# A change to a kernel

A Trainium2 kernel in raw Bass. Each change is traced through the code before it is run; then its result is given, and at the end why.

## The inputs

From the reference program:

~~~python
kernel_name = 'mk_conv_preact_d1_conv_nhwc512_r2_c3d0ce'
_drawn_inputs = setup_inputs
def setup_inputs(seed: int=0):
    np.random.seed(seed)
    _w = jnp.asarray
    def _rec_inputs():
        import jax
        import jax.numpy as jnp
        _gk = jax.random.key(seed)
        x = -0.0003957 + 1 * jax.random.normal(jax.random.fold_in(_gk, 1), (8, 56, 56, 256), jnp.float32)
        return x
    x = _rec_inputs()
    def _L0_conv_setup():
        import jax, jax.numpy as jnp
        import numpy as np
        DIM = 256
        HEADS = 8
        HEAD_DIM = DIM // HEADS
        N_WIN = 7
        TOPK = 4
        SCALE = DIM ** (-0.5)
        def _grid2seq(t, rs):
            B, C, H, W = t.shape
            rh, rw = (H // rs[0], W // rs[1])
            t = t.reshape(B, HEADS, HEAD_DIM, rh, rs[0], rw, rs[1])
            t = t.transpose(0, 1, 3, 5, 4, 6, 2)
            return (t.reshape(B, HEADS, rh * rw, rs[0] * rs[1], HEAD_DIM), rh, rw)
        def _seq2grid(t, rh, rw, rs):
            B, m, nreg, _, d = t.shape
            t = t.reshape(B, m, rh, rw, rs[0], rs[1], d)
            t = t.transpose(0, 1, 6, 2, 4, 3, 5)
            return t.reshape(B, m * d, rh * rs[0], rw * rs[1])
        key = jax.random.key(seed)
        ks = jax.random.split(key, 7)
        B, H, W = (8, 56, 56)
        x = jax.random.normal(ks[0], (B, H, W, DIM), dtype=jnp.float32)
        qkv_w = jax.random.normal(ks[1], (3 * DIM, DIM), dtype=jnp.float32) * DIM ** (-0.5)
        qkv_b = jnp.zeros((3 * DIM,), dtype=jnp.float32)
        lepe_w = jax.random.normal(ks[2], (DIM, 1, 3, 3), dtype=jnp.float32) * 0.1
        lepe_b = jnp.zeros((DIM,), dtype=jnp.float32)
        out_w = jax.random.normal(ks[3], (DIM, DIM), dtype=jnp.float32) * DIM ** (-0.5)
        out_b = jnp.zeros((DIM,), dtype=jnp.float32)
        return {'x': x, 'qkv_w': qkv_w, 'qkv_b': qkv_b, 'lepe_w': lepe_w, 'lepe_b': lepe_b, 'out_w': out_w, 'out_b': out_b}
    _L0_conv_all = _L0_conv_setup()
    _L0_conv_in = {k: v for k, v in _L0_conv_all.items() if k in ('qkv_w', 'qkv_b', 'lepe_w', 'lepe_b', 'out_w', 'out_b')}
    del _L0_conv_all
    return {'x': x, 'L0_conv_qkv_w': _L0_conv_in['qkv_w'], 'L0_conv_qkv_b': _L0_conv_in['qkv_b'], 'L0_conv_lepe_w': _L0_conv_in['lepe_w'], 'L0_conv_lepe_b': _L0_conv_in['lepe_b'], 'L0_conv_out_w': _L0_conv_in['out_w'], 'L0_conv_out_b': _L0_conv_in['out_b']}
def setup_inputs(seed=0):
    import zlib
    import numpy as np
    out = dict(_drawn_inputs(seed))
    spreads = {'L0_conv_qkv_b': (0.0, 0.1), 'L0_conv_lepe_b': (0.0, 0.1), 'L0_conv_out_b': (0.0, 0.1)}
    factors = {}
    for name, (base, spread) in spreads.items():
        noise = np.random.default_rng([zlib.crc32(name.encode()), seed]).standard_normal(out[name].shape)
        drawn = base * np.exp(spread * noise) if base else spread * noise
        out[name] = jnp.asarray(drawn.astype(out[name].dtype))
    for name, factor in factors.items():
        out[name] = (out[name] * factor).astype(out[name].dtype)
    return out
~~~

## The kernel

This version passes the check below. Lines that stand in the diff are not repeated here, as marked.

~~~python
from contextlib import ExitStack
import concourse.bass as bass
# ... lines 3 to 8 stand in the diff
P = 128
NB, H, W, C = 8, 56, 56, 256
HEADS, HD = 8, 32
NWIN, TOPK = 7, 4
RS = H // NWIN
RT = RS * RS
NREG = NWIN * NWIN
ROW = RS * W
TOK = H * W
KC = C // P
HG = P // HD
PAIRS = HEADS // 2
KEYS = TOPK * RT
CH = KEYS // P
TT = 2 * W
NT = ROW // TT
PADW = W + 2
GROUP = C // 32
# ... lines 27 to 32 stand in the diff
    x_img = x.rearrange("(b r) (j p) c -> b p (r j) c", b=NB, p=TT)
    with ExitStack() as ctx:
        def sb(name, shape, dt=F32):
            return ctx.enter_context(nc.sbuf_tensor(name, shape, dt))
        def sem(name):
            return ctx.enter_context(nc.semaphore(name))
        wqkv = sb("wqkv", [P, KC, 3 * C])
        wout = sb("wout", [P, KC, C])
        bqkv = sb("bqkv", [P, 3 * KC])
        bq_scaled = sb("bq_scaled", [P, KC])
        bout = sb("bout", [TT, C])
        taps = sb("taps", [P, KC, TAPS])
        btap = sb("btap", [P, KC])
        ident = sb("ident", [P, P])
        group = sb("group", [P, P])
        x_tok = sb("x_tok", [P, NWIN * NT * C])
        x_in = x_tok[0:TT, :].rearrange("p (t c) -> p t c", c=C)
        v_pad = x_tok[:, 0:KC * PADW * PADW].rearrange("p (k r c) -> p k r c", k=KC, r=PADW)
        xn = sb("xn", [P, KC, TOK])
        k_all = sb("k_all", [P, KC, TOK])
        v_tok = sb("v_tok", [RT, NREG, C])
        lepe = sb("lepe", [P, KC, TOK])
        q_blocks = sb("q_blocks", [P, KC, NWIN, HG, RT])
        o_row = sb("o_row", [P, KC, ROW])
        resid = sb("resid", [TT, NT, C])
        o_stage = sb("o_stage", [TT, NT, C])
        probs = sb("probs", [P, PAIRS, KEYS])
        v_row = probs[:, :, :].rearrange("p a b -> p (a b)")[:, 0:KC * ROW].rearrange("p (k t) -> p k t", k=KC)
        probs_t = sb("probs_t", [P, CH, HEADS * RT])
        k_sel = sb("k_sel", [P, 2, KC, KEYS])
        v_sel = sb("v_sel", [P, 2, CH, C])
        neg_max = sb("neg_max", [P, PAIRS])
        denom = sb("denom", [P, PAIRS])
        rdenom = sb("rdenom", [P, PAIRS])
        stats = sb("stats", [P, KC, NWIN, 6])
        mv = sb("mv", [P, KC, 2])
        dev = sb("dev", [P, KC])
        var2 = sb("var2", [P, KC])
        rstd = sb("rstd", [P, KC])
        neg_half = sb("neg_half", [P, KC])
        shift = sb("shift", [P, KC])
        x_sum = sb("x_sum", [P, KC, NREG])
        qk_mean = sb("qk_mean", [P, 2 * KC, NREG])
# ... lines 76 to 84 stand in the diff
        setup_done, zeros_done = sem("setup_done"), sem("zeros_done")
        x_turned, x_evac, stats_done, mean_done, mean_taken, var_done = map(
            sem, ("x_turned", "x_evac", "stats_done", "mean_done", "mean_taken", "var_done"))
        var_ready, scale_ready, row_normed, region_sums = map(sem, ("var_ready", "scale_ready", "row_normed", "region_sums"))
        var_eps, rstd_ready = sem("var_eps"), sem("rstd_ready")
        v_proj, k_proj, v_evac, k_evac, v_turned, v_tok_evac, pad_clear, pad_evac = map(
            sem, ("v_proj", "k_proj", "v_evac", "k_evac", "v_turned", "v_tok_evac", "pad_clear", "pad_evac"))
        means_proj, means_evac, affinity_done, top_done, lepe_done = map(
            sem, ("means_proj", "means_evac", "affinity_done", "top_done", "lepe_done"))
        q_proj, q_evac_act, q_evac_dve = sem("q_proj"), sem("q_evac_act"), sem("q_evac_dve")
        k_sel_done, scores_done, max_done, exp_done, probs_done = map(
            sem, ("k_sel_done", "scores_done", "max_done", "exp_done", "probs_done"))
        probs_turned, probs_t_evac, attn_done, o_row_done, out_proj, out_evac, resid_ready = map(
            sem, ("probs_turned", "probs_t_evac", "attn_done", "o_row_done", "out_proj", "out_evac", "resid_ready"))
        def by_region(flat):
            return flat.rearrange("p (g r c) -> p r g c", g=NWIN, r=RS)
        def by_image(flat):
            return flat.rearrange("p (r g c) -> p r g c", r=RS, g=NWIN)
        def q_block(s, k, h):
# ... lines 104 to 110 stand in the diff
        block = ctx.enter_context(nc.Block())
        @block.sync
        def _(sp):
            sp.dma_start(x_in, x_img[0]).then_inc(x_in_done, 16)
            sp.dma_start(ident[:], ident_d).then_inc(weights_in, 16)
            sp.dma_start(group[:], group_d).then_inc(weights_in, 16)
            sp.dma_start(wqkv[:], w_qkv.rearrange("(k p) o -> p k o", p=P)).then_inc(weights_in, 16)
            sp.dma_start(bqkv[:], b_qkv).then_inc(weights_in, 16)
            sp.dma_start(taps[:], w_tap).then_inc(weights_in, 16)
# ... lines 120 to 147 stand in the diff
                    sp.dma_start(x_in, x_img[b + 1]).then_inc(x_in_done, 16)
                with sp.Fori(1, NWIN) as rr:
                    store_row(b * NWIN + rr - 1)
                    regions(b, rr)
                store_row(b * NWIN + NWIN - 1)
# ... lines 153 to 159 stand in the diff
            pool.memset(q_blocks[:, :, :, :, :], 0.0).then_inc(zeros_done, 1)
            def add_bias(g):
                pool.wait_ge(resid_in, 16 * (g + 1))
                pool.tensor_tensor(resid[:], resid[:], bout[:, :].unsqueeze(1).to_broadcast([TT, NT, C]),
                                   ALU.add).then_inc(resid_ready, 1)
            def regions(b, rr):
# ... lines 166 to 180 stand in the diff
                pool.wait_ge(var_eps, b + 1)
                pool.tensor_tensor(rstd[:], var2[:], neg_half[:], ALU.pow).then_inc(rstd_ready, 1)
                wait_alone(pool, x_turned, KC * NWIN * (b + 1))
# ... lines 184 to 230 stand in the diff
                        n = KC * t + k
                        act.wait_ge(x_turned, KC * NWIN * b + n + 1)
                        act.copy(xn[:, k, ROW * t:ROW * (t + 1)], bank[n % 4][:, 0:ROW]).then_inc(x_evac, 1)
                act.wait_ge(scale_ready, b + 1)
                with act.Fori(0, NWIN) as rr:
                    g = b * NWIN + rr
# ... lines 237 to 244 stand in the diff
                                       bias=bqkv[:, 2 * KC + k:2 * KC + k + 1]).then_inc(v_evac, 1)
                    for k in range(KC):
                        act.wait_ge(k_proj, KC * g + k + 1)
# ... lines 248 to 254 stand in the diff
                act.wait_ge(means_proj, b + 1)
# ... lines 256 to 263 stand in the diff
            def settle(ins, base):
                own[0] += 1
                ins.then_inc(dve_self, 1)
                wait_alone(dve, dve_self, base + own[0])
            dve.wait_ge(weights_in, 16 * N_WEIGHTS)
# ... lines 269 to 276 stand in the diff
                for t in range(TAPS):
                    for k in range(KC):
                        src = v_pad[:, k, bass.ds(rr * RS + t // 3, RS), t % 3:t % 3 + W]
                        if t == 0:
                            ins = dve.tensor_scalar(o[k], src, taps[:, k, 0:1], btap[:, k:k + 1], ALU.mult, ALU.add)
                        else:
                            dve.wait_ge(dve_self, base + KC * (t - 1) + k + 1)
                            ins = dve.scalar_tensor_tensor(o[k], src, taps[:, k, t:t + 1], o[k], ALU.mult, ALU.add)
                        if t < TAPS - 1:
                            ins.then_inc(dve_self, 1)
                        elif k == KC - 1:
                            ins.then_inc(lepe_done, 1)
            def sums_row(b, rr):
                dve.wait_ge(row_normed, KC * (b * NWIN + rr + 1))
                for k in range(KC):
                    ins = dve.tensor_reduce(
# ... lines 293 to 351 stand in the diff
                own[0] = 0
                base = b * PER_IMAGE
                for k in range(KC):
                    last = dve.bn_aggr(mv[:, k, :], stats[:, k, :, :])
                last.then_inc(mean_done, 1)
                dve.wait_ge(mean_taken, b + 1)
                settle(dve.tensor_tensor(dev[:], mv[:, :, 0], bank[4][:, 0:KC], ALU.subtract), base)
                settle(dve.tensor_tensor(dev[:], dev[:], dev[:], ALU.mult), base)
                dve.tensor_tensor(var2[:], dev[:], mv[:, :, 1], ALU.add).then_inc(var_done, 1)
                dve.wait_ge(var_ready, b + 1)
                dve.tensor_scalar(var2[:], bank[5][:, 0:KC], EPS, None, ALU.add).then_inc(var_eps, 1)
                dve.wait_ge(rstd_ready, b + 1)
                dve.scalar_tensor_tensor(shift[:], bank[4][:, 0:KC], -1.0, rstd[:], ALU.mult,
                                         ALU.mult).then_inc(scale_ready, 1)
                sums_row(b, 0)
# ... lines 367 to 384 stand in the diff
            pe.wait_ge(zeros_done, 2)
            def project(dst, col, rr, done):
                for k in range(KC):
# ... lines 388 to 454 stand in the diff
                        last.then_inc(x_turned, 1)
                pe.wait_ge(mean_done, b + 1)
                pe.matmul(bank[4][:, 0:KC], group[:], mv[:, :, 0], start=True, stop=True).then_inc(mean_taken, 1)
# ... lines 458 to 475 stand in the diff
                            last = pe.transpose(bank[4 + reg // 2][0:RT, at:at + P],
                                                v_row[:, k, RT * reg:RT * (reg + 1)], ident[:])
# ... lines 478 to 499 stand in the diff
    from concourse.bass_utils import run_bass_kernel_spmd as run
    def chunked(a):
        a = np.asarray(a)
        return np.ascontiguousarray(np.moveaxis(a.reshape(-1, P, *a.shape[1:]), 0, 1))
    arrays = {
        "x": np.ascontiguousarray(np.asarray(x).reshape(NB * NWIN, ROW, C)),
        "w_qkv": np.ascontiguousarray(np.asarray(L0_conv_qkv_w).T),
        "w_out": np.ascontiguousarray(np.asarray(L0_conv_out_w).T),
        "b_qkv": chunked(L0_conv_qkv_b),
        "b_out": np.ascontiguousarray(np.broadcast_to(np.asarray(L0_conv_out_b), (TT, C))),
        "w_tap": chunked(np.asarray(L0_conv_lepe_w).reshape(C, TAPS)),
        "b_tap": chunked(L0_conv_lepe_b),
        "ident": np.eye(P, dtype=np.float32),
        "group": np.kron(np.eye(P // GROUP), np.full((GROUP, GROUP), 1.0 / GROUP)).astype(np.float32),
    }
    nc = bacc.Bacc("TRN2", target_bir_lowering=False, num_devices=1)
    args = [nc.dram_tensor(f"{n}_dram", list(a.shape), F32, kind="ExternalInput").ap() for n, a in arrays.items()]
    out = nc.dram_tensor("out_dram", [NB * NWIN, ROW, C], F32, kind="ExternalOutput").ap()
    attention_kernel(nc, *args, out)
    r = run(nc, [{f"{n}_dram": a for n, a in arrays.items()}], core_ids=[0])
    return r.results[0]["out_dram"].reshape(NB, H, W, C)
~~~

## The check

Each version is built for the chip and then run in the instruction-level simulator with its race detector on. The run must end, and the outputs must be finite and agree with the reference within bounds. A version can fail by a data race, a semaphore race, a deadlock, NaN or inf, wrong values, a read of memory that it has not written, or a refusal by the build. The simulator fills memory that was never written with NaN and refuses most reads of bytes that still belong to an earlier tile.

## Change 1, to the kernel above

~~~diff
--- before.py
+++ after.py
@@ -3,6 +3,7 @@
 from concourse import mybir
 F32 = mybir.dt.float32
 U32 = mybir.dt.uint32
+I32 = mybir.dt.int32
 ALU = mybir.AluOpType
 ACT = mybir.ActivationFunctionType
 AX = mybir.AxisListType
@@ -27,6 +28,9 @@
 EPS = 1e-5
 SCALE = C ** -0.5
 TAPS = 9
+IDX_BITS = 6
+BY_DMA = 3
+START = 1
 def attention_kernel(nc, x, w_qkv, w_out, b_qkv, b_out, w_tap, b_tap, ident_d, group_d, out):
     x_rows = x.rearrange("g (j p) c -> g p j c", p=TT)
     out_rows = out.rearrange("g (j p) c -> g p j c", p=TT)
@@ -76,9 +80,11 @@
         affinity = sb("affinity", [NREG, NREG])
         top = sb("top", [NREG, 8])
         top_idx = sb("top_idx", [NREG, 8], U32)
-        idx_row = sb("idx_row", [1, NREG * TOPK], U32)
+        packed_idx = sb("packed_idx", [NREG, TOPK], I32)
+        idx_row = sb("idx_row", [1, NREG], I32)
         bank = [ctx.enter_context(nc.psum_tensor(f"bank{i}", [P, 512], F32)) for i in range(8)]
         weights_in, x_in_done, idx_in = sem("weights_in"), sem("x_in_done"), sem("idx_in")
+        v_sel_done = sem("v_sel_done")
         v_sel_in = [sem("v_sel_in0"), sem("v_sel_in1")]
         resid_in, out_stored = sem("resid_in"), sem("out_stored")
         dve_self = sem("dve_self")
@@ -104,7 +110,13 @@
             return q_blocks[s, k, :, h, :].rearrange("p g (r c) -> p r g c", r=RS)
         def slot_uses(g, rc):
             return g * (4 if rc % 2 == 0 else 3) + rc // 2 + 1
+        q_bank = [bank[7], bank[3]]
         N_WEIGHTS = 8
+        def chosen(eng, rr, rc):
+            word = eng.value_load(idx_row[0:1, bass.ds(rr * NWIN + rc, 1)])
+            return [nc.s_assert_within((word >> (IDX_BITS * j)) & (2 ** IDX_BITS - 1), 0, NREG - 1,
+                                       skip_runtime_bounds_check_because="max_index gives one of the 49 regions")
+                    for j in range(TOPK)]
         def wait_alone(eng, semaphore, value):
             eng.wait_ge(semaphore, value)
             eng.wait_ge(weights_in, 16 * N_WEIGHTS)
@@ -120,28 +132,28 @@
             sp.dma_start(btap[:], b_tap).then_inc(weights_in, 16)
             sp.dma_start(wout[:], w_out.rearrange("(k p) o -> p k o", p=P)).then_inc(weights_in, 16)
             sp.dma_start(bout[:], b_out).then_inc(weights_in, 16)
+            sp.sem_inc(out_stored, START)
             def store_row(g):
-                sp.wait_ge(out_evac, 2 * g + 2)
+                sp.wait_ge(out_evac, START + 2 * g + 2)
                 sp.dma_start(out_rows[g], o_stage[:]).then_inc(out_stored, 16)
             def regions(b, rr):
                 g = b * NWIN + rr
                 for rc in range(NWIN):
                     r = g * NWIN + rc
-                    wait_alone(sp, attn_done, r - 1 if rc else r)
-                    for j in range(TOPK):
-                        reg = sp.value_load(idx_row[0:1, bass.ds((rr * NWIN + rc) * TOPK + j, 1)],
-                                            min_val=0, max_val=NREG - 1)
+                    reg = chosen(sp, rr, rc)
+                    wait_alone(sp, attn_done, START + (r - 1 if rc else r))
+                    for j in range(BY_DMA):
                         half = RT * (j % 2)
                         sp.dma_start(v_sel[half:half + RT, rc % 2, j // 2, :],
-                                     v_tok[:, bass.ds(reg, 1), :]).then_inc(v_sel_in[rc % 2], 16)
+                                     v_tok[:, bass.ds(reg[j], 1), :]).then_inc(v_sel_in[rc % 2], 16)
                     if rc == 2:
-                        sp.wait_ge(out_evac, 2 * g)
+                        sp.wait_ge(out_evac, START + 2 * g)
                         sp.dma_start(resid[:], x_rows[g]).then_inc(resid_in, 16)
             def image(b, last):
                 sp.wait_ge(top_done, b + 1)
-                sp.dma_start(idx_row[:], top_idx[:, 0:TOPK]).then_inc(idx_in, 16)
+                sp.dma_start(idx_row[:], packed_idx[:, 0:1]).then_inc(idx_in, 16)
                 wait_alone(sp, idx_in, 16 * (b + 1))
-                wait_alone(sp, v_tok_evac, 4 * NWIN * (b + 1))
+                wait_alone(sp, v_tok_evac, START + 4 * NWIN * (b + 1))
                 regions(b, 0)
                 if not last:
                     sp.wait_ge(lepe_done, NWIN * (b + 1))
@@ -153,7 +165,7 @@
             with sp.Fori(0, NB - 1) as b:
                 image(b, False)
             image(NB - 1, True)
-            sp.wait_ge(out_stored, 16 * NB * NWIN)
+            sp.wait_ge(out_stored, START + 16 * NB * NWIN)
         @block.gpsimd
         def _(pool):
             pool.memset(neg_half[:], -0.5).then_inc(zeros_done, 1)
@@ -166,15 +178,20 @@
                 g = b * NWIN + rr
                 for rc in range(NWIN):
                     r = g * NWIN + rc
-                    pool.wait_ge(scores_done, PAIRS * (r - 1) if rc else PAIRS * r)
+                    reg = chosen(pool, rr, rc)
+                    pool.wait_ge(scores_done, START + PAIRS * (r - 1 if rc else r))
                     for j in range(TOPK):
-                        reg = pool.value_load(idx_row[0:1, bass.ds((rr * NWIN + rc) * TOPK + j, 1)],
-                                              min_val=0, max_val=NREG - 1)
                         last = pool.tensor_copy(k_sel[:, rc % 2, :, RT * j:RT * (j + 1)],
-                                                k_all[:, :, bass.ds(reg * RT, RT)])
+                                                k_all[:, :, bass.ds(reg[j] * RT, RT)])
                     last.then_inc(k_sel_done, 1)
+                    pool.wait_ge(attn_done, START + (r - 1 if rc else r))
+                    pool.tensor_copy(v_sel[RT:2 * RT, rc % 2, 1, :],
+                                     v_tok[:, bass.ds(reg[BY_DMA], 1), :].rearrange("p n c -> p (n c)")
+                                     ).then_inc(v_sel_done, 1)
                     if rc == 4:
                         add_bias(g)
+            for s in (pad_evac,):
+                pool.sem_inc(s, START)
             pool.wait_ge(weights_in, 16 * N_WEIGHTS)
             with pool.Fori(0, NB) as b:
                 pool.wait_ge(zeros_done, 2)
@@ -184,47 +201,56 @@
                 pool.memset(v_pad[:, :, 0:PADW:PADW - 1, :], 0.0).then_inc(pad_clear, 1)
                 pool.memset(v_pad[:, :, 1:PADW - 1, 0:PADW:PADW - 1], 0.0).then_inc(pad_clear, 1)
                 with pool.Fori(0, NWIN) as rr:
-                    pool.wait_ge(v_evac, KC * (b * NWIN + rr + 1))
+                    pool.wait_ge(v_evac, START + KC * (b * NWIN + rr + 1))
                     for k in range(KC):
                         last = pool.tensor_copy(
                             v_pad[:, k, bass.ds(rr * RS + 1, RS), 1:1 + W].rearrange("p r (g c) -> p r g c", g=NWIN),
                             by_region(v_row[:, k, :]))
                     last.then_inc(pad_evac, 1)
                 pool.wait_ge(idx_in, 16 * (b + 1))
-                wait_alone(pool, k_evac, KC * NWIN * (b + 1))
+                wait_alone(pool, k_evac, START + KC * NWIN * (b + 1))
                 with pool.Fori(0, NWIN) as rr:
                     regions(b, rr)
         @block.scalar
         def _(act):
             act.wait_ge(weights_in, 16 * N_WEIGHTS)
             act.wait_ge(setup_done, 1)
-            def q_blocks_evac(g):
-                act.wait_ge(q_proj, 2 * g + 1)
-                for h in range(HG):
+            for s in (x_evac, v_evac, k_evac, v_tok_evac, probs_t_evac):
+                act.sem_inc(s, START)
+            def q_evac(g, k, heads):
+                act.wait_ge(q_proj, KC * g + k + 1)
+                for h in heads:
                     s = slice(HD * h, HD * (h + 1))
-                    last = act.activation(q_block(s, 0, h), by_image(bank[0][s, 0:ROW]), ACT.Identity,
-                                          bias=bq_scaled[s, 0:1], scale=SCALE)
+                    last = act.activation(q_block(s, k, h), by_image(q_bank[k][s, 0:ROW]), ACT.Identity,
+                                          bias=bq_scaled[s, k:k + 1], scale=SCALE)
                 last.then_inc(q_evac_act, 1)
-            def probs_t_out(r):
-                for c in range(CH):
-                    act.wait_ge(probs_turned, CH * r + c + 1)
-                    if c == 0:
-                        act.wait_ge(attn_done, r)
-                    act.copy(probs_t[:, c, :], bank[4 + c][:, :]).then_inc(probs_t_evac, 1)
-            def exps(r):
+            def probs_t_out(r, k):
+                act.wait_ge(probs_turned, KC * r + k + 1)
+                if k == 0:
+                    act.wait_ge(attn_done, START + r)
+                act.copy(probs_t[:, k, :], bank[4 + k][:, :]).then_inc(probs_t_evac, 1)
+            def exp(r, p):
+                act.wait_ge(max_done, PAIRS * r + p + 1)
+                act.activation(probs[:, p, :], bank[p][:, 0:KEYS], ACT.Exp, bias=neg_max[:, p:p + 1],
+                               accum_out=denom[:, p:p + 1]).then_inc(exp_done, 1)
+            def regions(b, rr, last):
+                g = b * NWIN + rr
                 for p in range(PAIRS):
-                    act.wait_ge(max_done, PAIRS * r + p + 1)
-                    if p == 0:
-                        act.wait_ge(probs_turned, CH * r)
-                    act.activation(probs[:, p, :], bank[p][:, 0:KEYS], ACT.Exp, bias=neg_max[:, p:p + 1],
-                                   accum_out=denom[:, p:p + 1]).then_inc(exp_done, 1)
-            def regions(b, rr):
-                g = b * NWIN + rr
-                q_blocks_evac(g)
-                for rc in range(NWIN):
+                    exp(g * NWIN, p)
+                for rc in range(NWIN - 1):
                     r = g * NWIN + rc
-                    exps(r)
-                    probs_t_out(r)
+                    exp(r + 1, 0)
+                    exp(r + 1, 1)
+                    probs_t_out(r, 0)
+                    exp(r + 1, 2)
+                    probs_t_out(r, 1)
+                    exp(r + 1, 3)
+                if not last:
+                    q_evac(g + 1, 0, range(HG))
+                for k in range(KC):
+                    probs_t_out(g * NWIN + NWIN - 1, k)
+                if not last:
+                    q_evac(g + 1, 1, range(HG // 2))
             with act.Fori(0, NB) as b:
                 for t in range(NWIN):
                     for k in range(KC):
@@ -237,8 +263,8 @@
                     for k in range(KC):
                         act.activation(xn[:, k, bass.ds(rr * ROW, ROW)], xn[:, k, bass.ds(rr * ROW, ROW)], ACT.Identity,
                                        bias=shift[:, k:k + 1], scale=rstd[:, k:k + 1]).then_inc(row_normed, 1)
-                    act.wait_ge(v_turned, 4 * g)
-                    act.wait_ge(pad_evac, g)
+                    act.wait_ge(v_turned, START + 4 * g)
+                    act.wait_ge(pad_evac, START + g)
                     for k in range(KC):
                         act.wait_ge(v_proj, KC * g + k + 1)
                         act.activation(by_region(v_row[:, k, :]), by_image(bank[2 + k][:, 0:ROW]), ACT.Identity,
@@ -248,7 +274,7 @@
                         act.activation(by_region(k_all[:, k, bass.ds(rr * ROW, ROW)]), by_image(bank[k][:, 0:ROW]),
                                        ACT.Identity, bias=bqkv[:, KC + k:KC + k + 1]).then_inc(k_evac, 1)
                     for m in range(4):
-                        act.wait_ge(v_turned, 4 * g + m + 1)
+                        act.wait_ge(v_turned, START + 4 * g + m + 1)
                         n = min(2, NWIN - 2 * m)
                         act.copy(v_tok[:, bass.ds(rr * NWIN + 2 * m, n), :],
                                  bank[4 + m][0:RT, 0:n * C].rearrange("p (n c) -> p n c", n=n)).then_inc(v_tok_evac, 1)
@@ -256,8 +282,11 @@
                 for m in range(2 * KC):
                     act.activation(qk_mean[:, m, :], bank[0][:, NREG * m:NREG * (m + 1)], ACT.Identity,
                                    bias=bqkv[:, m:m + 1], scale=1.0 / RT).then_inc(means_evac, 1)
-                with act.Fori(0, NWIN) as rr:
-                    regions(b, rr)
+                q_evac(b * NWIN, 0, range(HG))
+                q_evac(b * NWIN, 1, range(HG // 2))
+                with act.Fori(0, NWIN - 1) as rr:
+                    regions(b, rr, False)
+                regions(b, NWIN - 1, True)
         @block.vector
         def _(dve):
             own = [0]
@@ -269,8 +298,9 @@
             dve.tensor_scalar(bq_scaled[:], bqkv[:, 0:KC], SCALE, None, ALU.mult).then_inc(setup_done, 1)
             PER_REGION = PAIRS
             SELF_A2 = 2
-            SELF_TOP = 2
+            SELF_TOP = 5
             LEPE_ROW = KC * (TAPS - 1)
+            IN_B = SELF_A2 + SELF_TOP + NWIN * LEPE_ROW
             PER_IMAGE = SELF_A2 + SELF_TOP + NWIN * LEPE_ROW + NREG * PER_REGION
             def lepe_row(base, rr):
                 o = [lepe[:, k, bass.ds(rr * ROW, ROW)].rearrange("p (r c) -> p r c", c=W) for k in range(KC)]
@@ -293,59 +323,72 @@
                         x_sum[:, k, bass.ds(rr * NWIN, NWIN)],
                         xn[:, k, bass.ds(rr * ROW, ROW)].rearrange("p (r g c) -> p g r c", r=RS, g=NWIN), AX.XY, ALU.add)
                 ins.then_inc(region_sums, 1)
-            def q_blocks_evac(g):
-                dve.wait_ge(q_proj, 2 * g + 2)
-                for h in range(HG):
+            for s in (out_evac, o_row_done):
+                dve.sem_inc(s, START)
+            def q_evac(g):
+                dve.wait_ge(q_proj, KC * g + KC)
+                for h in range(HG // 2, HG):
                     s = slice(HD * h, HD * (h + 1))
-                    last = dve.tensor_scalar(q_block(s, 1, h), by_image(bank[1][s, 0:ROW]), SCALE,
+                    last = dve.tensor_scalar(q_block(s, 1, h), by_image(q_bank[1][s, 0:ROW]), SCALE,
                                              bq_scaled[s, 1:2], ALU.mult, ALU.add)
                 last.then_inc(q_evac_dve, 1)
-            def out_row(g):
-                dve.wait_ge(resid_ready, g + 1)
-                dve.wait_ge(out_stored, 16 * g)
-                for m in range(2):
-                    dve.wait_ge(out_proj, 2 * g + m + 1)
-                    dve.tensor_tensor(o_stage[:, 2 * m:2 * m + 2, :],
-                                      bank[2 + m][0:TT, :].rearrange("p (j c) -> p j c", j=2),
-                                      resid[:, 2 * m:2 * m + 2, :], ALU.add).then_inc(out_evac, 1)
+            def out_half(g, m):
+                if m == 0:
+                    dve.wait_ge(resid_ready, g + 1)
+                    dve.wait_ge(out_stored, START + 16 * g)
+                dve.wait_ge(out_proj, 2 * g + m + 1)
+                dve.tensor_tensor(o_stage[:, 2 * m:2 * m + 2, :],
+                                  bank[7][0:TT, :].rearrange("p (j c) -> p j c", j=2),
+                                  resid[:, 2 * m:2 * m + 2, :], ALU.add).then_inc(out_evac, 1)
             def maximum(r, p):
-                dve.wait_ge(scores_done, PAIRS * r + p + 1)
+                dve.wait_ge(scores_done, START + PAIRS * r + p + 1)
                 dve.tensor_reduce(neg_max[:, p:p + 1], bank[p][:, 0:KEYS], AX.X, ALU.max,
                                   negate=True).then_inc(max_done, 1)
-            def divide(r, p, base):
+            def invert(r, p):
                 dve.wait_ge(exp_done, PAIRS * r + p + 1)
                 dve.reciprocal(rdenom[:, p:p + 1], denom[:, p:p + 1]).then_inc(dve_self, 1)
+            def divide(p, base):
                 dve.wait_ge(dve_self, base + p + 1)
                 dve.tensor_scalar(probs[:, p, :], probs[:, p, :], rdenom[:, p:p + 1], None,
                                   ALU.mult).then_inc(probs_done, 1)
             def take_region(r, b, rr, rc):
-                dve.wait_ge(attn_done, r + 1)
+                dve.wait_ge(attn_done, START + r + 1)
                 cols = slice(RS * rc, RS * (rc + 1))
                 dve.tensor_tensor(o_row[:, :, :].rearrange("p k (r c) -> p k r c", c=W)[:, :, :, cols],
                                   bank[6][:, 0:KC * RT].rearrange("p (k r c) -> p k r c", k=KC, r=RS),
                                   lepe[:, :, bass.ds(rr * ROW, ROW)].rearrange("p k (r c) -> p k r c", c=W)[:, :, :, cols],
                                   ALU.add).then_inc(o_row_done, 1)
-            def regions(b, rr, first):
+            def regions(b, rr, first, last):
                 g = b * NWIN + rr
-                q_blocks_evac(g)
-                if not first:
-                    out_row(g - 1)
                 for rc in range(NWIN):
                     r = g * NWIN + rc
-                    base = b * PER_IMAGE + SELF_A2 + SELF_TOP + NWIN * LEPE_ROW + (rr * NWIN + rc) * PER_REGION
-                    for p in range(3):
-                        maximum(r, p)
-                    divide(r, 0, base)
+                    base = b * PER_IMAGE + IN_B + (rr * NWIN + rc) * PER_REGION
+                    maximum(r, 0)
+                    maximum(r, 1)
+                    if rc == 0 and not first:
+                        out_half(g - 1, 0)
+                    invert(r, 0)
+                    divide(0, base)
+                    invert(r, 1)
+                    if rc > 1:
+                        take_region(r - 2, b, rr, rc - 2)
+                    divide(1, base)
+                    maximum(r, 2)
                     maximum(r, 3)
-                    for p in range(1, PAIRS):
-                        divide(r, p, base)
-                    if rc > 0:
-                        take_region(r - 1, b, rr, rc - 1)
+                    if rc == 0 and not first:
+                        out_half(g - 1, 1)
+                    invert(r, 2)
+                    divide(2, base)
+                    invert(r, 3)
+                    divide(3, base)
+                take_region(g * NWIN + NWIN - 2, b, rr, NWIN - 2)
+                if not last:
+                    q_evac(g + 1)
                 take_region(g * NWIN + NWIN - 1, b, rr, NWIN - 1)
             with dve.Fori(0, NB) as b:
                 for t in range(NWIN):
                     for k in range(KC):
-                        dve.wait_ge(x_evac, KC * NWIN * b + KC * t + k + 1)
+                        dve.wait_ge(x_evac, START + KC * NWIN * b + KC * t + k + 1)
                         last = dve.bn_stats(stats[:, k, t, :], xn[:, k, ROW * t:ROW * (t + 1)])
                 last.then_inc(stats_done, 1)
                 wait_alone(dve, stats_done, b + 1)
@@ -367,18 +410,30 @@
                 wait_alone(dve, pad_clear, 2 * (b + 1))
                 with dve.Fori(1, NWIN) as rr:
                     sums_row(b, rr)
-                    dve.wait_ge(pad_evac, b * NWIN + rr + 1)
+                    dve.wait_ge(pad_evac, START + b * NWIN + rr + 1)
                     lepe_row(b * PER_IMAGE + SELF_A2 + (rr - 1) * LEPE_ROW, rr - 1)
-                lepe_row(b * PER_IMAGE + SELF_A2 + (NWIN - 1) * LEPE_ROW, NWIN - 1)
-                own[0] = SELF_A2 + NWIN * LEPE_ROW
+                own[0] = SELF_A2 + (NWIN - 1) * LEPE_ROW
                 dve.wait_ge(affinity_done, b + 1)
                 settle(dve.tensor_copy(affinity[:], bank[7][0:NREG, 0:NREG]), base)
                 settle(dve.max(top[:], affinity[:]), base)
-                dve.max_index(top_idx[:], top[:], affinity[:]).then_inc(top_done, 1)
-                regions(b, 0, True)
-                with dve.Fori(1, NWIN) as rr:
-                    regions(b, rr, False)
-                out_row(b * NWIN + NWIN - 1)
+                settle(dve.max_index(top_idx[:], top[:], affinity[:]), base)
+                word = top_idx[:, TOPK - 1:TOPK]
+                for j in range(TOPK - 2, -1, -1):
+                    ins = dve.scalar_tensor_tensor(packed_idx[:, j:j + 1], word, float(2 ** IDX_BITS),
+                                                   top_idx[:, j:j + 1], ALU.mult, ALU.add)
+                    word = packed_idx[:, j:j + 1]
+                    if j:
+                        settle(ins, base)
+                    else:
+                        ins.then_inc(top_done, 1)
+                lepe_row(base + SELF_A2 + SELF_TOP + (NWIN - 1) * LEPE_ROW, NWIN - 1)
+                q_evac(b * NWIN)
+                regions(b, 0, True, False)
+                with dve.Fori(1, NWIN - 1) as rr:
+                    regions(b, rr, False, False)
+                regions(b, NWIN - 1, False, True)
+                for m in range(2):
+                    out_half(b * NWIN + NWIN - 1, m)
         @block.tensor
         def _(pe):
             pe.wait_ge(weights_in, 16 * N_WEIGHTS)
@@ -388,67 +443,85 @@
                     last = pe.matmul(dst[:, 0:ROW], wqkv[:, k, col:col + P], xn[:, k, bass.ds(rr * ROW, ROW)],
                                      start=(k == 0), stop=(k == KC - 1))
                 last.then_inc(done, 1)
-            def out_row(g):
-                pe.wait_ge(o_row_done, NWIN * (g + 1))
-                for m in range(2):
-                    for j in (2 * m, 2 * m + 1):
-                        for k in range(KC):
-                            last = pe.matmul(bank[2 + m][0:TT, C * (j % 2):C * (j % 2 + 1)],
-                                             o_row[:, k, TT * j:TT * (j + 1)], wout[:, k, :],
-                                             start=(k == 0), stop=(k == KC - 1))
-                    last.then_inc(out_proj, 1)
-            def scores(r, rc):
-                pe.wait_ge(k_sel_done, r + 1)
-                for p in range(PAIRS):
-                    k, h = divmod(2 * p, HG)
-                    pe.matmul(bank[p][:, 0:KEYS], q_blocks[:, k, rc, h:h + 2, :].rearrange("p h t -> p (h t)"),
-                              k_sel[:, rc % 2, k, :], start=True, stop=True).then_inc(scores_done, 1)
-            def turn_probs(r):
-                pe.wait_ge(probs_t_evac, CH * r)
-                for p in range(PAIRS):
-                    pe.wait_ge(probs_done, PAIRS * r + p + 1)
-                    for c in range(CH):
-                        t = pe.transpose(bank[4 + c][:, P * p:P * (p + 1)], probs[:, p, P * c:P * (c + 1)], ident[:])
-                        if p == PAIRS - 1:
-                            t.then_inc(probs_turned, 1)
+            for s in (scores_done, attn_done, v_turned):
+                pe.sem_inc(s, START)
+            def out_half(g, m):
+                if m == 0:
+                    pe.wait_ge(o_row_done, START + NWIN * (g + 1))
+                    pe.wait_ge(q_evac_act, KC * g + KC - 1)
+                pe.wait_ge(out_evac, START + 2 * g + m)
+                for j in (2 * m, 2 * m + 1):
+                    for k in range(KC):
+                        last = pe.matmul(bank[7][0:TT, C * (j % 2):C * (j % 2 + 1)],
+                                         o_row[:, k, TT * j:TT * (j + 1)], wout[:, k, :],
+                                         start=(k == 0), stop=(k == KC - 1))
+                last.then_inc(out_proj, 1)
+            def scores(r, rc, p):
+                if p == 0:
+                    pe.wait_ge(k_sel_done, r + 1)
+                k, h = divmod(2 * p, HG)
+                pe.matmul(bank[p][:, 0:KEYS], q_blocks[:, k, rc, h:h + 2, :].rearrange("p h t -> p (h t)"),
+                          k_sel[:, rc % 2, k, :], start=True, stop=True).then_inc(scores_done, 1)
+            def turn_probs(r, p):
+                k = p // 2
+                if p % 2 == 0:
+                    pe.wait_ge(probs_t_evac, START + KC * (r - 1) + k + 1)
+                pe.wait_ge(probs_done, PAIRS * r + p + 1)
+                for c in range(CH):
+                    at = P * (CH * (p % 2) + c)
+                    t = pe.transpose(bank[4 + k][:, at:at + P], probs[:, p, P * c:P * (c + 1)], ident[:])
+                if p % 2:
+                    t.then_inc(probs_turned, 1)
             def attend(g, r, rc):
-                pe.wait_ge(probs_t_evac, CH * (r + 1))
-                pe.wait_ge(v_sel_in[rc % 2], 16 * TOPK * slot_uses(g, rc))
-                pe.wait_ge(o_row_done, r)
-                for k in range(KC):
+                pe.wait_ge(v_sel_in[rc % 2], 16 * BY_DMA * slot_uses(g, rc))
+                pe.wait_ge(v_sel_done, r + 1)
+                pe.wait_ge(o_row_done, START + r)
+                for k in range(KC):
+                    pe.wait_ge(probs_t_evac, START + KC * r + k + 1)
                     for c in range(CH):
                         for h in range(HG):
                             head = HG * k + h
+                            at = RT * (2 * CH * (h // 2) + 2 * c + h % 2)
                             last = pe.matmul(bank[6][HD * h:HD * (h + 1), RT * k:RT * (k + 1)],
                                              v_sel[:, rc % 2, c, HD * head:HD * (head + 1)],
-                                             probs_t[:, c, RT * head:RT * (head + 1)],
+                                             probs_t[:, k, at:at + RT],
                                              start=(c == 0), stop=(c == CH - 1))
                 last.then_inc(attn_done, 1)
-            def regions(b, rr, first):
+            def regions(b, rr, first, last):
                 g = b * NWIN + rr
-                for k in range(KC):
-                    project(bank[k], P * k, rr, q_proj)
+                pe.wait_ge(q_evac_act, KC * g + 1)
+                scores(g * NWIN, 0, 0)
+                scores(g * NWIN, 0, 1)
                 if not first:
-                    out_row(g - 1)
-                pe.wait_ge(q_evac_act, g + 1)
+                    out_half(g - 1, 0)
+                pe.wait_ge(q_evac_act, KC * g + 2)
                 pe.wait_ge(q_evac_dve, g + 1)
+                scores(g * NWIN, 0, 2)
+                scores(g * NWIN, 0, 3)
                 if not first:
-                    pe.wait_ge(out_evac, 2 * g)
-                scores(g * NWIN, 0)
+                    out_half(g - 1, 1)
                 for rc in range(NWIN):
                     r = g * NWIN + rc
-                    turn_probs(r)
-                    if rc + 1 < NWIN:
-                        scores(r + 1, rc + 1)
-                    attend(g, r, rc)
+                    if rc == NWIN - 1 and not last:
+                        pe.wait_ge(out_evac, START + 2 * g)
+                        project(q_bank[0], 0, rr + 1, q_proj)
+                    for p in range(PAIRS):
+                        turn_probs(r, p)
+                        if rc + 1 < NWIN:
+                            scores(r + 1, rc + 1, p)
+                        if p == 1 and rc:
+                            attend(g, r - 1, rc - 1)
+                if not last:
+                    project(q_bank[1], P, rr + 1, q_proj)
+                attend(g, g * NWIN + NWIN - 1, NWIN - 1)
             with pe.Fori(0, NB) as b:
                 pe.wait_ge(x_in_done, 16 * (b + 1))
-                pe.wait_ge(out_evac, 2 * NWIN * b)
+                pe.wait_ge(out_evac, START + 2 * NWIN * b)
                 for t in range(NWIN):
                     for k in range(KC):
                         n = KC * t + k
                         if n >= 4:
-                            pe.wait_ge(x_evac, KC * NWIN * b + n - 3)
+                            pe.wait_ge(x_evac, START + KC * NWIN * b + n - 3)
                         for j in range(NT):
                             last = pe.transpose(bank[n % 4][:, TT * j:TT * (j + 1)],
                                                 x_in[:, NT * t + j, P * k:P * (k + 1)], ident[0:TT, 0:TT])
@@ -458,18 +531,18 @@
                 pe.wait_ge(var_done, b + 1)
                 pe.matmul(bank[5][:, 0:KC], group[:], var2[:], start=True, stop=True).then_inc(var_ready, 1)
                 pe.wait_ge(scale_ready, b + 1)
-                wait_alone(pe, x_evac, KC * NWIN * (b + 1))
+                wait_alone(pe, x_evac, START + KC * NWIN * (b + 1))
                 with pe.Fori(0, NWIN) as rr:
                     g = b * NWIN + rr
                     pe.wait_ge(row_normed, KC * (g + 1))
-                    pe.wait_ge(v_evac, KC * g)
+                    pe.wait_ge(v_evac, START + KC * g)
                     for k in range(KC):
                         project(bank[2 + k], 2 * C + P * k, rr, v_proj)
-                    pe.wait_ge(k_evac, KC * g)
+                    pe.wait_ge(k_evac, START + KC * g)
                     for k in range(KC):
                         project(bank[k], C + P * k, rr, k_proj)
-                    pe.wait_ge(v_evac, KC * (g + 1))
-                    wait_alone(pe, v_tok_evac, 4 * g)
+                    pe.wait_ge(v_evac, START + KC * (g + 1))
+                    wait_alone(pe, v_tok_evac, START + 4 * g)
                     for reg in range(NWIN):
                         for k in range(KC):
                             at = C * (reg % 2) + P * k
@@ -478,22 +551,26 @@
                         if reg % 2 or reg == NWIN - 1:
                             last.then_inc(v_turned, 1)
                 pe.wait_ge(region_sums, NWIN * (b + 1))
-                pe.wait_ge(k_evac, KC * NWIN * (b + 1))
+                pe.wait_ge(k_evac, START + KC * NWIN * (b + 1))
                 for m in range(2 * KC):
                     for k in range(KC):
                         last = pe.matmul(bank[0][:, NREG * m:NREG * (m + 1)], wqkv[:, k, P * m:P * (m + 1)],
                                          x_sum[:, k, :], start=(k == 0), stop=(k == KC - 1))
                 last.then_inc(means_proj, 1)
                 pe.wait_ge(means_evac, 2 * KC * (b + 1))
-                pe.wait_ge(v_tok_evac, 4 * NWIN * (b + 1))
+                pe.wait_ge(v_tok_evac, START + 4 * NWIN * (b + 1))
                 for k in range(KC):
                     last = pe.matmul(bank[7][0:NREG, 0:NREG], qk_mean[:, k, :], qk_mean[:, KC + k, :],
                                      start=(k == 0), stop=(k == KC - 1))
                 last.then_inc(affinity_done, 1)
-                regions(b, 0, True)
-                with pe.Fori(1, NWIN) as rr:
-                    regions(b, rr, False)
-                out_row(b * NWIN + NWIN - 1)
+                for k in range(KC):
+                    project(q_bank[k], P * k, 0, q_proj)
+                regions(b, 0, True, False)
+                with pe.Fori(1, NWIN - 1) as rr:
+                    regions(b, rr, False, False)
+                regions(b, NWIN - 1, False, True)
+                for m in range(2):
+                    out_half(b * NWIN + NWIN - 1, m)
 def kernel(x, L0_conv_qkv_w, L0_conv_qkv_b, L0_conv_lepe_w, L0_conv_lepe_b, L0_conv_out_w, L0_conv_out_b):
     import numpy as np
     import concourse.bacc as bacc
~~~

### Trace

1. Hunks in diff order.
 - Constants: `I32`, `IDX_BITS`, `BY_DMA = 3`, `START = 1`.
 - Buffers: `packed_idx` [49,4] I32, `idx_row` shrinks to [1,49], `v_sel_done` added.
 - `q_bank = [bank[7], bank[3]]`; `chosen` unpacks four 6-bit fields.
 - SP: `START` on `out_stored`; three value DMAs per region; new `idx_row` source.
 - Pool: fourth value region copied into `v_sel`; `START` on `pad_evac`.
 - ACT: `START` on five semaphores; `q_evac`, `exp` and `probs_t_out` reordered; `probs_t` laid out by `k`.
 - DVE: `SELF_TOP = 5`; packing; last `lepe_row` moved after `top_done`; `out_half`, `invert`, `divide` and `take_region` reordered.
 - PE: per-pair `scores`/`turn_probs`; `out_half` in bank 7; `attend` one region late; query projections in banks 7 and 3, the first pair placed right after the affinity matmuls.

2. Packing. The loop runs j = 2, 1, 0: packed[2] = top3·64 + top2, packed[1] = packed[2]·64 + top1, packed[0] = packed[1]·64 + top0. The largest word is 48·(262144+4096+64+1) = 12,782,640, below 2^24, so fp32 arithmetic is exact; the Trainium skill's Vector page gives that limit. `(word >> 6j) & 63` returns top j. This closes.

3. `dve_self` counts. Settles: 2 for the variance, 6 rows of 16 before the affinity (98), then copy, max, max_index, j=2 and j=1, giving 103. The last row uses `base + SELF_A2 + SELF_TOP + 96` = 103 and ends at 119 = `IN_B`. Four inverts per region follow. The counts agree.

4. `START`. Do all waits carry it? `attn_done`, `scores_done`, `out_evac`, `o_row_done`, `x_evac`, `v_evac`, `k_evac`, `v_tok_evac`, `pad_evac`, `v_turned`, `probs_t_evac` and `out_stored` do, in every printed wait. `turn_probs` at r=0, k=0 waits 1−2+0+1 = 0 and k=1 waits 1, both met. `out_stored` mixes a `sem_inc` of 1 by SP with DMA increments of 16, all issued by SP, and its waits are 1+16g, so no partial DMA count reaches one. Whether the builder accepts a DMA semaphore that starts at 1 is not shown.

5. Probabilities. Old `exps` waited `probs_turned`, now removed. Does `exp(r+1, p)` overwrite `probs[:, p]` before it is turned? PE issues `turn_probs(r, p)` before `scores(r + 1, rc + 1, p)`, matmuls complete in order, and `exp` waits `max_done`, which follows `scores_done`. This closes. Layout: the transpose lands at 128·(2(p%2)+c) and `attend` reads 64·(4(h//2)+2c+h%2), the same address, in bank 4+k / `probs_t[:, k]`.

6. Slots. `v_sel` at rc=1 waits `attn_done` 1+(r−1), so attends through r−2 are done; slot 1 was last used by rc=5 of the previous row. At rc=0 the wait covers r−1. The DMA count per slot is 48 times uses, and the Pool part has `v_sel_done >= r+1`. The Pool copy reads partitions 0–63 and writes 64–127; the Trainium skill does not say that this is refused.

7. Progress in a middle trip. Pool issues `k_sel(r+1)` after `v_sel(r)`, which needs attend r−2; PE runs that in trip r−1, before `scores(r+1, ...)`. PE `attend(r-1)` in trip r waits `o_row_done >= 1 + r − 1`, so region r−2 must be taken. DVE runs `take_region(r - 2, ...)` before `divide(1, base)`, and PE's `turn_probs(r, 1)` needs that divide anyway. No cycle.

8. Row boundary. At rc=6, `project(q_bank[0], 0, rr + 1, q_proj)` follows `out_evac >= START + 2g`, so both halves of row g−1 have left bank 7. `out_half(g-1, 0)` is behind `q_evac_act >= 2g+1`, so the query for row g has left bank 7. `out_half(g-1, 1)` waits `out_evac` for half 0. Bank 3 is projected after `turn_probs(r, 3)`, hence after its exp read. Its two readers split at partition 64, so ACT and DVE use different quadrants. Good within the steady loop.

9. First row of an image. The PE order is
 `last = pe.matmul(bank[7][0:NREG, 0:NREG], ...)`, `last.then_inc(affinity_done, 1)`, `for k in range(KC): project(q_bank[k], P * k, 0, q_proj)`.
 With k=0 the target is bank 7, [128, 0:448]. Does anything hold PE until the affinity has been read? The reader is DVE: `dve.wait_ge(affinity_done, b + 1)` then `tensor_copy(affinity[:], bank[7][0:NREG, 0:NREG])`. DVE starts that copy only after `affinity_done`, at the same moment PE is free to go on.

10. Candidates for an ordering. `project` is printed whole: two matmuls and an increment, no wait. The last PE waits before it are `means_evac` and `v_tok_evac`, both by ACT and both earlier than the affinity matmul. `q_proj` runs from PE to the evacuations, the wrong direction. The operands `wqkv` and `xn` are long ready. The first PE wait afterwards, `q_evac_act >= 2g+1` in `regions`, stands behind the overwrite.

11. Bytes and quadrants: the copy reads partitions 0–48, columns 0–48; the projection writes all 128 partitions, columns 0–447, with `start=True`. They overlap exactly, in quadrants 0 and 1 of one bank. The old code projected queries into banks 0 and 1, so bank 7 was next written by `turn_probs`, behind exps and divides that follow the DVE copy. Moving the query to bank 7 removed that separation. The PSUM page of the Trainium skill calls a TensorE write and a VectorE read of one bank and quadrant at once a collision, with wrong data for the reader. This happens in image 0 already, since DVE's copy and PE's projection are both released by the affinity matmul.

12. Remaining places. The moved `lepe_row` still precedes SP's x reload through `lepe_done`, and later `divide` waits order it before `take_region` of row 6. `probs`, which aliases `v_row`, is first written after DVE has waited for all `pad_evac`. `idx_row` is rewritten only after the next `top_done`. No second fault appears there.

13. Weighing. The bank 7 conflict between the first query projection and the affinity read has no ordering on any schedule, occurs in the first image, and the run uses the race detector. Wrong regions would be only its later consequence. The unprinted acceptance of the `out_stored` start value and of the Pool partition move is the smaller risk. Forecast: a data race on `bank[7]`.

Verdict before the run: it fails with a data race (chance of passing: 4 in 100).

### Result

The version failed with a data race.

~~~text
PsumBankConflict: PSUM bank conflict (core 0): DVE READ(bank7) and the earlier PE WRITE(bank7) both use PSUM bank 7, partitions 0-31, and nothing orders them: the earlier instruction is PE instruction #224 and engine DVE is only synchronized with PE instructions through #222.
Prior Instruction I-4334 :  PE Matmult out=[dt.float32@bank7_set:[[512, 128], [1, 448]]] in=[dt.float32@xn_set+3136:[[6272, 128], [1, 448]], dt.float32@wqkv_set+768:[[1536, 128], [1, 128]]] start_tensor_calc=False stop_tensor_calc=True tile_size=(128, 128) tile_position=(0, 0)  update:S[q_proj]++1
Current Instruction I-2843 : DVE TensorCopy wait:S[affinity_done]>=R[DVE_tmp_2562] out=[dt.float32@affinity_set:[[49, 49], [1, 49]]] in=[dt.float32@bank7_set:[[512, 49], [1, 49]]]  update:S[dve_self]++1
Prior Instruction Traceback:
  File
~~~

## Trying a fix

Step 11 already found this. The current instruction is DVE's affinity copy from `bank7`; the prior one, PE #224, is the first query projection's second matmul, while DVE is synchronized only through #222. PE needs a wait on DVE after that copy; `top_done` supplies it before the writes.

~~~diff
--- before.py
+++ after.py
@@ -564,4 +564,5 @@
                                      start=(k == 0), stop=(k == KC - 1))
                 last.then_inc(affinity_done, 1)
+                pe.wait_ge(top_done, b + 1)
                 for k in range(KC):
                     project(q_bank[k], P * k, 0, q_proj)
~~~

`top_done` reaches `b + 1` only after DVE has settled its copy, so bank 7 is read before PE projects into it. From `affinity_done` to `top_done` DVE waits only on itself, so no cycle arises. The next increment needs the next affinity matmuls, which follow this wait, so its count is stable. The remaining risk is a later fault in code the first run never reached, such as the Pool value copy or the `START` counts. Chance of passing: 85 in 100.

The patched version failed with a data race.

~~~text
RaceCondition: Serialization hazard (Pool instruction with Q7 core 4 writing SBUF partitions 64-79 then Pool instruction with Q7 core 0 writing SBUF partitions 64-79): the earlier instruction is Pool instruction #28 and engine Pool is only synchronized with Pool instructions through #24 when the current instruction issues; two Q7 cores both reading, or both writing, the same 16 SBUF partitions at the same time can corrupt data and hang the Pool engine (seen on trn2 hardware). Make the Pool engine wait for the earlier instruction's completion before it issues the current one.
Earlier instruction:
I-1416 :  PL TensorCopy out=[dt.float32@k_sel_set+192:[[1024, 128], [256, 2], [1, 64]]] in=[dt.float32@k_all_set:R[Pool_tmp_1425][[6272, 128], [3136, 2], [1, 64]]]  update:S[k_sel_done]++1
Current instruction:
[cut]
~~~

### A second try, on top of the first

The `bank7` fault is gone; another that it hid now shows. The earlier instruction, Pool #28, is the fourth `k_sel` copy: offset 192 is 64 times j = 3. It starts at partition 0, so core 4 writes 64-79. The current instruction is cut, but the next Pool copy is the change's `v_sel` copy. It reads `v_tok` from partition 0 and writes from 64; counted from its input's start, core 0 writes 64-79. Pool is synchronized only through #24, since `attn_done` says nothing of the last four copies. The repair here makes Pool wait for `k_sel_done` before the shifted copy. The mirror slip follows it: the next `k_sel` copy or `add_bias` can run while core 0 still writes there, so `v_sel_done` must be waited for as well. Both count one per region, hence `r + 1`.

~~~diff
--- before.py
+++ after.py
@@ -185,8 +185,10 @@
                                                 k_all[:, :, bass.ds(reg[j] * RT, RT)])
                     last.then_inc(k_sel_done, 1)
+                    pool.wait_ge(k_sel_done, r + 1)
                     pool.wait_ge(attn_done, START + (r - 1 if rc else r))
                     pool.tensor_copy(v_sel[RT:2 * RT, rc % 2, 1, :],
                                      v_tok[:, bass.ds(reg[BY_DMA], 1), :].rearrange("p n c -> p (n c)")
                                      ).then_inc(v_sel_done, 1)
+                    pool.wait_ge(v_sel_done, r + 1)
                     if rc == 4:
                         add_bias(g)
~~~

Both waits are for increments that Pool's preceding copies make themselves, so they add no cycle, and neither semaphore can advance further before Pool passes its wait. They separate the shifted copy from its aligned neighbours on both sides; every other printed Pool instruction starts at partition 0. What remains is a later fault that this early stop hid, for instance in the row boundaries or the reordered evacuations, where recounting the printed waits shows none. Chance of passing: 82 in 100.

The patched version passed the check.

The passing run confirms the three waits together; the patched version was not run on a chip. The patch cures the Pool fault. The second try counts the cores "from its input's start"; for the written bytes they are counted from the start of the output, partition 64, and so core 0 writes 64–79. The patch gives up the overlap of Pool's cores around the shifted copy; the change's split of the value loads stays. No run tested the `v_sel_done` wait alone. The first try's `top_done` wait is wider than the copy needs: it also holds PE through `max`, `max_index` and the packing.

## Why change 1 failed

For the first fault the rule is that of the PSUM page: a TensorE write and a VectorE read of one bank and quadrant need an ordering. Before the change the queries went to banks 0 and 1. The next write of bank 7 was the next image's V transposes, `bank[4 + reg // 2]` with `reg` = 6, behind PE's `out_evac` wait.

The second fault's rule comes from its message: two Q7 cores that both read or both write the same 16 partitions need a completion wait between the two Pool instructions. The cores are counted from the start partition of the operand, so an output that starts at partition 64 gives partitions 64–79 to core 0, where an output that starts at partition 0 gives them to core 4. Program order on Pool does not hold the cores against each other. Before the change every printed Pool instruction began at partition 0 on both sides, so one core kept one group of partitions.

A chip would be harmed if the bank 7 accesses overlap: the skill page reports `PSUM_COLLISION` and wrong data for the reader, and the projection also overwrites the affinity values.

The trace in hindsight. The forecast was right about the first failure. Steps 9 to 11 decided it.

The trace missed the second fault. Step 6 looked at the Pool copy from partitions 0–63 to 64–127 and asked only whether it is refused, not which cores write the output. Step 13 then called that move part of the smaller risk; it was what stopped the next run.

Step 3 stands: recounted, 2 + 5 + 7·16 = 119 = `IN_B`.

Step 11 is false where it says that in the old code bank 7 was next written by `turn_probs`. That function wrote `bank[4 + c]` with c below `CH` = 2, so banks 4 and 5. The step's conclusion stands: moving the query to bank 7 removed the separation.

The patched version keeps `START` on `out_stored` and the shifted Pool copy, and it passed, so the check accepts both.

To carry over. When a change moves a matmul's destination to another PSUM bank, list the last access by another engine to the quadrants of that bank which the matmul writes, and find a wait on the writing engine that follows that access; a semaphore raised by the earlier matmul orders the reader only, not the next write. When two Pool instructions touch the same 16 partitions through operands that start at different partitions, work out which core serves them in each; where the cores differ and both write, or both read, the second instruction needs a wait for the first one's completion or an explicit drain before it, unless an earlier wait already gives it. Here that put a wait on each side of the copy.
